# A change to a kernel

A Trainium2 kernel in raw Bass. Each change is traced through the code before it is run; then its result is given, and at the end why.

## The inputs

From the reference program:

~~~python
kernel_name = 'mk_gnn_ffn_d2_gnn_r8_8d4dd6'
~~~

The reference program's inputs, by name, type and shape:

~~~text
x: float32 [6250, 256]
src: int32 [206250]
dst: int32 [206250]
edge_attr_3: float32 [206250, 3]
L0_gnn_W: float32 [256, 256]
L0_gnn_a_src: float32 [8, 32]
L0_gnn_a_dst: float32 [8, 32]
L0_gnn_edge_W: float32 [256, 3]
L0_gnn_edge_b: float32 [256]
L0_gnn_bias: float32 [256]
L0_ffn_Wr: float32 [256, 8]
L0_ffn_br: float32 [8]
L0_ffn_ln_g: float32 [8, 256]
L0_ffn_ln_b: float32 [8, 256]
L0_ffn_W1: float32 [8, 256, 1024]
L0_ffn_b1: float32 [8, 1024]
L0_ffn_W2: float32 [8, 1024, 256]
L0_ffn_b2: float32 [8, 256]
L1_gnn_W: float32 [256, 256]
L1_gnn_attn_l: float32 [1, 8, 32]
L1_gnn_attn_r: float32 [1, 8, 32]
L1_gnn_bias: float32 [256]
L1_ffn_gate_w: float32 [256, 8]
L1_ffn_gate_b: float32 [8]
L1_ffn_w1: float32 [8, 256, 1024]
L1_ffn_b1: float32 [8, 1024]
L1_ffn_w2: float32 [8, 1024, 256]
L1_ffn_b2: float32 [8, 256]
~~~

## The kernel

This version passes the check below. Parts that the changes do not touch are left out, as marked.

~~~python
from contextlib import ExitStack
import numpy as np
import concourse.bass as bass
from concourse import mybir
F32 = mybir.dt.float32
BF16 = mybir.dt.bfloat16
I32 = mybir.dt.int32
ALU = mybir.AluOpType
ACT = mybir.ActivationFunctionType
AX_X = mybir.AxisListType.X
P = 128
N, D, E = 6250, 256, 206250
HEADS, DH = 8, 32
NT = -(-N // P)
NP = NT * P
# ... lines 16 to 32 stand in the diff
EPS = 1e-5
ROW = D + HEADS
PAIRS = 9
K_ENC = PAIRS * 4
def semaphores(nc, ctx, prefix):
# ... lines 38 to 41 left out
    def sem(name):
        taken.append(nc.alloc_semaphore(prefix + name))
        return taken[-1]
    ctx.callback(retire)
    return sem
def hold(eng, sem, value, passed):
    eng.wait_ge(sem, value)
    eng.sem_inc(passed, 1)
def plan_phase(nc, io, dr):
    with ExitStack() as ctx:
        sb = lambda n, s, d: ctx.enter_context(nc.sbuf_tensor("pl_" + n, s, d))
        ps = lambda n, s: ctx.enter_context(nc.psum_tensor("pl_" + n, s, F32))
        sem = semaphores(nc, ctx, "pl_")
        dst_i = sb("dst_i", [P, EC], I32)
        src_i = sb("src_i", [P, EC], I32)
        dst_f = sb("dst_f", [P, EC], F32)
        pmax = sb("pmax", [P, EC], F32)
        smin = sb("smin", [P, EC], F32)
        attr = sb("attr", [P, EC, 3], F32)
        rest = sb("rest", [P, 3, EC], F32)
# ... lines 62 to 101 stand in the diff
            nc.gpsimd.memset(ident[:, :], 0.0).then_inc(s_const, 1)
            nc.gpsimd.memset(upper[:, :], 1.0).then_inc(s_const, 1)
            nc.gpsimd.memset(allone[:, :], 1.0).then_inc(s_const, 1)
            pool.wait_ge(s_const, 3)
            nc.gpsimd.affine_select(out=ident[:, :], in_=ident[:, :], compare_op=ALU.not_equal, fill=1.0, base=0,
                                    pattern=[[-1, P]], channel_multiplier=1).then_inc(s_const, 1)
            nc.gpsimd.affine_select(out=upper[:, :], in_=upper[:, :], compare_op=ALU.is_ge, fill=0.0, base=0,
# ... lines 109 to 127 stand in the diff
            with pool.Fori(0, tiles) as u:
                hold(pool, s_bt, u * 2 + 1, s_go)
                pool.indirect_dma_start(winb[:, :], None, dr["win"][:, :],
# ... lines 131 to 152 stand in the diff
            tiles = sp.value_load(nbi[0:1, 1:2], min_val=1, max_val=MAXB // P)
            with sp.Fori(0, tiles) as u:
# ... lines 155 to 187 stand in the diff
            pe.wait_ge(s_cum, 1)
            for t in range(WT):
                mm = nc.tensor.matmul(pb[:, t * P:(t + 1) * P], cum[:, t:t + 1].to_broadcast([P, P]), ident[:, :],
                                      start=True, stop=True)
            mm.then_inc(s_pe, 1)
        @block.vector
        def _(v):
            steps = [0]
            def done(ins):
# ... lines 197 to 210 stand in the diff
            done(nc.vector.tensor_copy(ends[:, 0:1], pmax[:, EC - 1:EC]))
            nc.vector.tensor_copy(ends[:, 1:2], smin[:, 0:1]).then_inc(s_ends, 1)
            v.wait_ge(s_pe, 1)
            done(nc.vector.memset(erow[:, :, :], -1.0))
            done(nc.vector.memset(erow[0:1, 3, :], float(PAD_DST)))
            done(nc.vector.tensor_copy(erow[0:1, 0, 0:P], pt[0:1, 0:P]))
            done(nc.vector.tensor_copy(erow[0:1, 1, 0:P], pt[0:1, P:2 * P]))
            done(nc.vector.tensor_tensor_scan(erow[0:1, 2, 1:P + 1], erow[0:1, 0, 0:P], erow[0:1, 0, 0:P], -1.0, ALU.max, ALU.max))
            nc.vector.tensor_tensor_scan(erow[0:1, 3, P - 2::-1], erow[0:1, 1, P - 1:0:-1], erow[0:1, 1, P - 1:0:-1],
                                         float(PAD_DST), ALU.min, ALU.min).then_inc(s_scan, 1)
            v.wait_ge(s_pe, 2)
# ... lines 222 to 307 stand in the diff
        sb = lambda n, s, d: ctx.enter_context(nc.sbuf_tensor(f"n{layer}_" + n, s, d))
        ps = lambda n, s: ctx.enter_context(nc.psum_tensor(f"n{layer}_" + n, s, F32))
        sem = semaphores(nc, ctx, f"n{layer}_")
        U = 7
# ... lines 312 to 323 left out
        ident = sb("ident", [P, P], F32)
# ... lines 325 to 329 left out
        row = sb("row", [P, U, ROW], F32)
        wcol = sb("wcol", [P, U, HEADS, 2], F32)
        ps_x = ps("ps_x", [P, 2, 512])
        ps_h = ps("ps_h", [P, 2, 512])
        ps_t = ps("ps_t", [P, 2, 512])
        ps_a = ps("ps_a", [P, 2, 512])
        s_x = [sem(f"x{c}") for c in range(U)]
        s_w, s_const, s_zero, s_stat, s_var, s_std, s_xn, s_chain = (sem(n) for n in ("w", "const", "zero", "stat", "var", "std", "xn", "chain"))
        s_wt, s_wts, s_amat, s_xt, s_xts, s_h, s_hts, s_hrow, s_a, s_acp, s_pass, s_passp, s_xg, s_pa = (
            sem(n) for n in ("wt", "wts", "amat", "xt", "xts", "h", "hts", "hrow", "a", "acp", "pass", "passp", "xg", "pa"))
# ... lines 340 to 343 left out
        left = lambda i, k: i * U + (k + 1 if k else 2)
# ... lines 345 to 464 left out
            def done(ins):
                steps[0] += 1
                ins.then_inc(s_chain, 1)
                v.wait_ge(s_chain, steps[0])
# ... lines 469 to 514 left out
def edge_phase(nc, io, dr, layer):
    first = layer == 0
    with ExitStack() as ctx:
        sb = lambda n, s, d: ctx.enter_context(nc.sbuf_tensor(f"e{layer}_" + n, s, d))
        ps = lambda n, s: ctx.enter_context(nc.psum_tensor(f"e{layer}_" + n, s, F32))
        sem = semaphores(nc, ctx, f"e{layer}_")
        ident = sb("ident", [P, P], F32)
# ... lines 522 to 528 left out
        wc = sb("wc", [P, UN, 2], F32)
        nf = sb("nf", [P, UN], F32)
        htw = sb("htw", [P, UN, 2, WIN], F32)
        at = sb("at", [K_ENC, UN, BE], BF16)
        rows = sb("rows", [P, UN, CH, ROW], F32)
        arep = sb("arep", [P, 2, CH, WIN, HEADS], F32)
        encr = sb("encr", [P, 2, 2, BE], F32)
        bd = sb("bd", [P, 2, 2, P], F32)
        mask = sb("mask", [P, 2, BE], F32)
# ... lines 538 to 540 left out
        prob = sb("prob", [P, 2, BE], F32)
        pt = sb("pt", [P, 2, CH * P], F32)
# ... lines 543 to 548 left out
        dia = sb("dia", [P, HEADS, DH], F32)
        dg = sb("dg", [P, DH], F32)
        acc = sb("acc", [P, DH], F32)
        res = sb("res", [P, UN, DH], F32)
        nbi = sb("nbi", [1, 4], I32)
        tab = sb("tab", [1, 2 * UN, 2], I32)
        w_st = sb("w_st", [4, D], F32)
# ... lines 556 to 564 stand in the diff
        s_rows = [sem(f"rows{k}") for k in range(UN)]
        s_enc, s_relu, s_bd, s_s, s_a, s_lk, s_exp, s_t, s_pt, s_o, s_fin, s_out = (
            sem(n) for n in ("enc", "relu", "bd", "s", "a", "lk", "exp", "t", "pt", "o", "fin", "out"))
        s_rep, s_tab = sem("rep"), sem("tab")
# ... lines 569 to 578 stand in the diff
        block = ctx.enter_context(nc.Block())
        @block.sync
        def _(sp):
            sp.dma_start(nbi[0:1, :], dr["nblk"][:, :]).then_inc(s_nb, 16)
            if first:
                with nc.allow_non_contiguous_dma(reason="a 256 x 3 matrix transposed, once"):
                    sp.dma_start(w_st[0:3, :], io["L0_gnn_edge_W"].rearrange("o c -> c o")).then_inc(s_w, 16)
                sp.dma_start(w_st[3:4, :], io["L0_gnn_edge_b"].rearrange("(a o) -> a o", a=1)).then_inc(s_w, 16)
# ... lines 587 to 589 left out
                        sp.dma_start(w_enc[12 * k + 4 * i:12 * k + 4 * i + 4, :], w_part[:, k, :]).then_inc(s_we, 16)
            def fetch(step):
                sp.dma_start(tab[0:1, :, :].rearrange("a r c -> a (r c)"),
# ... lines 593 to 615 stand in the diff
            sp.sem_inc(s_out, 16 * UN)
            steps = steps_of(sp)
            with sp.Fori(0, steps) as i:
# ... lines 619 to 629 left out
        def _(pool):
            nc.gpsimd.memset(ident[:, :], 0.0).then_inc(s_const, 1)
            nc.gpsimd.memset(hmask[:, :, :], 1.0).then_inc(s_const, 1)
            pool.wait_ge(s_const, 2)
            nc.gpsimd.affine_select(out=ident[:, :], in_=ident[:, :], compare_op=ALU.not_equal, fill=1.0, base=0,
                                    pattern=[[-1, P]], channel_multiplier=1).then_inc(s_const, 1)
            nc.gpsimd.affine_select(out=hmask[:, :, :], in_=hmask[:, :, :], compare_op=ALU.is_ge, fill=0.0, base=0,
                                    pattern=[[P, 2], [-DH, HEADS]], channel_multiplier=1).then_inc(s_const, 1)
# ... lines 638 to 647 left out
            for k in range(UN):
                pool.wait_ge(s_load[k], n_load)
                for j in range(CH):
                    pool.indirect_dma_start(rows[0:CK, k, j, :], None, dr["table"][:, :],
                                            bass.IndirectOffsetOnAxis(idx[0:CK, k, j:j + 1], 0)).then_inc(s_rows[k], 16)
# ... lines 653 to 657 left out
            for k in range(UN):
                hold(pool, s_rows[k], steps * (16 * CH) + 16 * CH, s_pg)
        @block.tensor
        def _(pe):
            pe.wait_ge(s_const, 7)
            if first:
                pe.wait_ge(s_we, 16 * 9)
            pe.sem_inc(s_o, 1)
            def enc(b, k, turns, half):
# ... lines 667 to 695 stand in the diff
                hold(pe, s_fin, b + 1, s_pp)
                for j in range(CH):
                    mm = nc.tensor.matmul(ps_o[:, p, 0:D], pt[0:CK, p, j * P:(j + 1) * P], rows[0:CK, k, j, 0:D],
                                          start=(j == 0), stop=(j == CH - 1))
                mm.then_inc(s_o, 1)
            def encs(b):
                for half in range(2):
                    if first:
                        enc(b, b, 0, half)
# ... lines 705 to 729 left out
        def _(act):
            act.sem_inc(s_relu, 1)
            act.sem_inc(s_pt, 1)
            def relu(b, p, half):
# ... lines 734 to 740 stand in the diff
                    hold(act, s_s, b - 1, s_pa)
                nc.scalar.copy(arep[0:CK, p, :, :, :], rows[0:CK, k, :, D:ROW].unsqueeze(2).to_broadcast([CK, CH, WIN, HEADS])).then_inc(s_rep, 1)
            def copy_t(b, p):
# ... lines 744 to 750 stand in the diff
                nc.scalar.activation(prob[:, p, :], lk[:, p, :], ACT.Exp, bias=negm[:, k:k + 1],
                                     accum_out=denb[:, k:k + 1]).then_inc(s_exp, 1)
            def relus(b, p):
                for half in range(2):
                    if first:
                        relu(b, p, half)
# ... lines 757 to 778 left out
        def _(v):
# ... lines 780 to 801 left out
            v.sem_inc(s_a, 1)
            v.sem_inc(s_fin, 2)
            def diagonal(k, turns, p):
                hold(v, s_load[k], turns * n_load + n_load, s_pv)
                for half in range(2):
                    ins = nc.vector.tensor_tensor(bd[:, p, half, :].rearrange("p (t h) -> p t h", h=HEADS),
                                                  htw[:, k, half, :].unsqueeze(2).to_broadcast([P, WIN, HEADS]),
                                                  hmask[:, half, :].unsqueeze(1).to_broadcast([P, WIN, HEADS]), ALU.mult)
                ins.then_inc(s_bd, 1)
            FIN, SCO = 6, 6
            def counted(base):
                n = [0]
                def did(ins):
                    ins.then_inc(s_v, 1)
                    n[0] += 1
                    return base + n[0]
                return n, did
            def need(count):
                hold(v, s_v, count, s_pv)
# ... lines 821 to 828 stand in the diff
                                            own[:, :].unsqueeze(2).to_broadcast([P, HEADS, DH]), ALU.mult))
                return did(nc.vector.scalar_tensor_tensor(den[:, 0:1], den[:, 0:1], corr[:, k:k + 1], denb[:, k:k + 1], ALU.mult, ALU.add))
            def sums_b(c_den, did):
# ... lines 832 to 838 left out
            def sums_d(b, c_acc, k):
                need(c_acc)
                hold(v, s_out, b * 16 + 16, s_pv)
                nc.vector.tensor_scalar(res[:, k, :], acc[:, :], den[:, 2:3], None, ALU.mult).then_inc(s_fin, 1)
# ... lines 843 to 845 left out
            def step(b, k, turns, p, base, sums):
# ... lines 847 to 852 left out
                if inside:
                    c_pos = sums_b(c_den, did)
                else:
# ... lines 856 to 862 stand in the diff
                if behind:
                    diagonal(kn, turns if k + 1 < UN else turns + 1, 1 - p)
                hold(v, s_a, b + 2, s_pv)
                c_mx = did(nc.vector.tensor_scalar(mx[:, 1:2], mx[:, 0:1], wc[:, k, 1:2], -1.0, ALU.add, ALU.mult))
                c_z = did(nc.vector.tensor_scalar(z[:, :], x[:, :], wc[:, k, 1:2], 0.2, ALU.add, ALU.mult))
                need(c_mx)
                did(nc.vector.tensor_tensor(nmo[:, k:k + 1], negm[:, kp:kp + 1], nf[:, k:k + 1], ALU.subtract))
# ... lines 870 to 895 left out
TB = 256
SUB = TB // P
EXP, FF = 8, 1024
FC = FF // P
DC = D // P
# ... lines 901 to 905 left out
def ffn_phases(nc, io, dr, layer, src, out):
# ... lines 907 to 915 left out
    with ExitStack() as outer:
# ... lines 917 to 932 left out
            ident = sb("ident", [P, P], F32)
            upper = sb("upper", [P, P], F32)
            allone = sb("allone", [P, P], F32)
# ... lines 936 to 949 left out
            valid = sb("valid", [P, NT], F32)
            c1 = sb("c1", [P, 10, NT], F32)
# ... lines 952 to 1059 left out
                def done(ins):
                    steps[0] += 1
                    ins.then_inc(s_chain, 1)
                    v.wait_ge(s_chain, steps[0])
                def tt(o, a, b, op):
                    done(nc.vector.tensor_tensor(o, a, b, op))
                def ts(o, a, s1, s2, *ops):
                    done(nc.vector.tensor_scalar(o, a, s1, s2, *ops))
# ... lines 1068 to 1194 left out
            ident = sb("ident", [P, P], F32)
# ... lines 1196 to 1203 left out
            hT = sb("hT", [P, 2, FC, TB], F32)
# ... lines 1205 to 1314 left out
        with ExitStack() as ctx:
# ... lines 1316 to 1320 left out
            part = sb("part", [P, R, D], F32)
# ... lines 1322 to 1333 left out
            def _(v):
# ... lines 1335 to 1337 left out
                with v.Fori(0, NT // R) as i:
# ... lines 1339 to 1351 left out
                    if not first:
# ... lines 1353 to 1355 left out
                        nc.vector.tensor_scalar(flag[:, 2, :, :], part[:, :, :], -FMAX, None, ALU.is_lt).then_inc(s_fl, 1)
                        for n in range(3):
                            hold(v, s_fl, i * 4 + (n + 1), s_pv)
                            nc.vector.copy_predicated(part[:, :, :], flag[:, n, :, :],
                                                      zero[:, n, :].unsqueeze(1).to_broadcast([P, R, D])).then_inc(s_fl, 1)
                        hold(v, s_fl, i * 4 + 4, s_pv)
                        rows = xs[:, bass.ds(i * R, R), :]
                        nc.vector.tensor_tensor(rows, rows, part[:, :, :], ALU.add).then_inc(s_res, R)
                        hold(v, s_res, i * R + R, s_pv)
            @block.sync
            def _(sp):
                rest = N - (NT - 1) * P
                for c in range(R):
                    sp.wait_ge(s_res, (c + 1) * R)
                    n = R if first or c < R - 1 else R - 1
                    sp.dma_start(out[c * R * P:(c * R + n) * P, :].rearrange("(t p) d -> p t d", p=P),
                                 xs[:, c * R:c * R + n, :]).then_inc(s_out, 16)
                if not first:
                    sp.dma_start(out[(NT - 1) * P:N, :], xs[0:rest, NT - 1, :]).then_inc(s_out, 16)
# ... lines 1375 to 1382 stand in the diff
                            ("xb", [(max_blocks(2) + 4) * TB + 2 * P, D], F32), ("yb", [(max_blocks(2) + 4) * TB + 2 * P, D], F32)):
        dr[name] = nc.dram_tensor("sc_" + name, shape, dt).ap()
    return dr
def build(nc, io, out):
    dr = scratch(nc)
    plan_phase(nc, io, dr)
    node_phase(nc, io, dr, 0)
    edge_phase(nc, io, dr, 0)
# ... lines 1391 to 1398 left out
def kernel(**inputs):
# ... lines 1400 to 1402 left out
    arrays, io = {}, {}
# ... lines 1404 to 1406 left out
        io[name] = nc.dram_tensor(f"in_{name}_dram", a.shape, mybir.dt.from_np(a.dtype), kind="ExternalInput").ap()
# ... lines 1408 to 1411 left out
~~~

## The check

Each version is built for the chip and then run in the instruction-level simulator with its race detector on. The run must end, and the outputs must be finite and agree with the reference within bounds. A version can fail by a data race, a semaphore race, a deadlock, NaN or inf, wrong values, a read of memory that it has not written, or a refusal by the build. The simulator fills memory that was never written with NaN and refuses most reads of bytes that still belong to an earlier tile. The race detector takes semaphore waits and drains, with what follows from them, as order. Queue order serves between TensorE's matmuls and transposes, except in the row-tile case below; on another engine it does not order a compute instruction's write after an earlier compute instruction's read, whatever the distance. It also counts as data races, when nothing orders them, two engines on one PSUM bank and 32-partition quadrant, reads included; two matmuls from different row tiles of one tiling mode into one bank and quadrant; and two Pool instructions in which different Q7 cores both read or both write the same 16 partitions, the cores being counted from each operand's start partition. A wait on an engine's compute instruction covers its earlier compute instructions. Most reads of SBUF or PSUM bytes last written under another tensor's name are refused, padding included.

## Change 1, to the kernel above

~~~diff
--- before.py
+++ after.py
@@ -16,17 +16,22 @@
 EC = -(-E // P)
 E_LAST = E - (P - 1) * EC
 WIN = P // HEADS
-NW = -(-N // WIN)
-WT = -(-(NW + 1) // P)
-MEAN = -(-E * WIN // N)
-CH = -(-(MEAN + 2 * int(MEAN ** 0.5)) // P)
+STEP = 484
+NI = -(-E // STEP)
+IT = -(-NI // P)
+MAXW = NI + -(-N // WIN)
+WT = -(-(MAXW + 1) // P)
+RB = 256
+NR = P * EC // RB
+CH = 4
 CK = P
 BE = CH * CK
 UN = 6
 TAIL = BE * (UN + 6)
 EP = P * EC + TAIL
-MAXB = NW * (-(-E // BE)) + P * 2
+MAXB = MAXW * (-(-E // BE)) + P * 2
 MAXB = -(-MAXB // P) * P
+PARTS = 12
 PAD_DST = 100000
 MASKED = -1.0e30
 FLOOR = -1.0e20
@@ -62,40 +67,51 @@
         part = sb("part", [P, 3, 3, EC], BF16)
         ones = sb("ones", [P, 2, EC], BF16)
         tail_i = sb("tail_i", [2, TAIL], I32)
-        tail_b = sb("tail_b", [12, TAIL], BF16)
+        tail_b = sb("tail_b", [PARTS, TAIL], BF16)
+        zpad = sb("zpad", [NP - N, D], F32)
         ident = sb("ident", [P, P], F32)
         upper = sb("upper", [P, P], F32)
         allone = sb("allone", [P, P], F32)
         ends = sb("ends", [P, 4], F32)
         erow = sb("erow", [1, 4, P + 1], F32)
-        bnd = sb("bnd", [P, 2, P], F32)
+        brow = sb("brow", [1, 2, NR], F32)
+        vg = sb("vg", [P, 2, IT], F32)
+        iv = sb("iv", [P, 3, IT], F32)
+        offi = sb("offi", [P, IT], F32)
+        irow = sb("irow", [P, 4, IT * P], F32)
+        jcol = sb("jcol", [P, WT], F32)
+        wv = sb("wv", [P, 3, WT], F32)
         thr = sb("thr", [P, 2, WT], F32)
         cnt = sb("cnt", [P, 2, WT], F32)
         rix = sb("rix", [P, 2, WT], I32)
-        rows = sb("rows", [P, 2, EC], F32)
-        junk = sb("junk", [P, EC], F32)
+        found = sb("found", [P, 4, RB], F32)
+        junk = sb("junk", [P, 1024], F32)
         lohi = sb("lohi", [P, 2, WT], F32)
         nb = sb("nb", [P, 4, WT], F32)
         valid = sb("valid", [P, WT], F32)
         cum = sb("cum", [P, WT], F32)
         off = sb("off", [P, WT], F32)
-        win = sb("win", [P, WT, 2], F32)
+        win = sb("win", [P, WT, 3], F32)
         cumrow = sb("cumrow", [P, WT * P], F32)
         bcol = sb("bcol", [P, 1], F32)
         bw = sb("bw", [P, 6], F32)
         bwi = sb("bwi", [P, 2], I32)
         wi = sb("wi", [P, 1], I32)
-        winb = sb("winb", [P, 2], F32)
+        winb = sb("winb", [P, 3], F32)
         nbf = sb("nbf", [1, 4], F32)
         nbi = sb("nbi", [1, 4], I32)
         pt = ps("pt", [P, 512])
-        pb = ps("pb", [P, 512])
+        pb = ps("pb", [P, 1024])
         pc = ps("pc", [P, 512])
+        pn = ps("pn", [P, 2, 1024])
         s_in, s_attr, s_pad, s_const, s_pe, s_tab = (sem(n) for n in ("in", "attr", "pad", "const", "pe", "tab"))
-        s_out, s_row, s_wq, s_wg, s_bt = (sem(n) for n in ("out", "row", "wq", "wg", "bt"))
-        s_pass, s_split = sem("pass"), sem("split")
+        s_out, s_row, s_wq, s_bt, s_rix, s_zp = (sem(n) for n in ("out", "row", "wq", "bt", "rix", "zp"))
+        s_pass, s_split, s_rest, s_bl, s_grid = (sem(n) for n in ("pass", "split", "rest", "bl", "grid"))
         s_win, s_go, s_cp, s_step, s_chain, s_tile = (sem(n) for n in ("win", "go", "cp", "step", "chain", "tile"))
-        s_ends, s_scan, s_final, s_parts, s_nb, s_cum, s_blk = (sem(n) for n in ("ends", "scan", "final", "parts", "nb", "cum", "blk"))
+        s_ends, s_scan, s_final, s_iv, s_cumi, s_nb, s_cum, s_blk = (
+            sem(n) for n in ("ends", "scan", "final", "iv", "cumi", "nb", "cum", "blk"))
+        s_wg = [sem(f"wg{k}") for k in range(4)]
+        full = NI // P
         block = ctx.enter_context(nc.Block())
         @block.gpsimd
         def _(pool):
@@ -109,19 +125,25 @@
                                     pattern=[[1, P]], channel_multiplier=-1).then_inc(s_const, 1)
             nc.gpsimd.iota(bcol[:, :], pattern=[[0, 1]], base=0, channel_multiplier=1,
                            allow_small_or_imprecise_dtypes=True).then_inc(s_const, 1)
-            for s in range(2):
-                nc.gpsimd.iota(thr[:, s, :], pattern=[[WIN * P, WT]], base=WIN * s, channel_multiplier=WIN,
-                               allow_small_or_imprecise_dtypes=True).then_inc(s_const, 1)
-            pool.wait_ge(s_row, 1)
+            nc.gpsimd.iota(jcol[:, :], pattern=[[P, WT]], base=0, channel_multiplier=1,
+                           allow_small_or_imprecise_dtypes=True).then_inc(s_const, 1)
+            pool.wait_ge(s_attr, 32)
+            pool.wait_ge(s_split, 1)
+            nc.gpsimd.tensor_tensor(rest[:, :, :], attr[:, :, :].rearrange("p e c -> p c e"), part[:, 0, :, :],
+                                    ALU.subtract).then_inc(s_rest, 1)
+            pool.wait_ge(s_rest, 1)
+            pool.wait_ge(s_split, 2)
+            nc.gpsimd.tensor_tensor(rest[:, :, :], rest[:, :, :], part[:, 1, :, :], ALU.subtract).then_inc(s_rest, 1)
             pool.wait_ge(s_out, 32)
             for s in range(2):
+                pool.wait_ge(s_rix, s + 1)
                 for t in range(WT):
                     k = s * WT + t
-                    if k:
-                        pool.wait_ge(s_cp, k)
-                    pool.indirect_dma_start(rows[:, 0, :], None, (dr["pmax"] if s == 0 else dr["smin"])[:, :],
-                                            bass.IndirectOffsetOnAxis(rix[:, s, t:t + 1], 0)).then_inc(s_wg, 16)
-                    pool.wait_ge(s_wg, 16 * (k + 1))
+                    if k >= 4:
+                        pool.wait_ge(s_cp, k - 3)
+                    pool.indirect_dma_start(found[:, k % 4, :], None,
+                                            (dr["pmax"] if s == 0 else dr["smin"]).rearrange("(r k) -> r k", k=RB),
+                                            bass.IndirectOffsetOnAxis(rix[:, s, t:t + 1], 0)).then_inc(s_wg[k % 4], 16)
             pool.wait_ge(s_win, 16)
             pool.wait_ge(s_step, 1)
             tiles = pool.value_load(nbi[0:1, 1:2], min_val=1, max_val=MAXB // P)
@@ -131,22 +153,35 @@
                                         bass.IndirectOffsetOnAxis(wi[:, 0:1], 0)).then_inc(s_wq, 16)
         @block.sync
         def _(sp):
-            for tile, name, pad in ((dst_i, "dst", s_pad), (src_i, "src", s_pad)):
-                sp.wait_ge(s_pad, 3)
-                v = io[name]
-                sp.dma_start(tile[0:P - 1, :], v[0:(P - 1) * EC].rearrange("(p e) -> p e", p=P - 1)).then_inc(s_in, 16)
-                sp.dma_start(tile[P - 1:P, 0:E_LAST], v[(P - 1) * EC:E].rearrange("(p e) -> p e", p=1)).then_inc(s_in, 16)
+            sp.wait_ge(s_pad, 1)
+            v = io["dst"]
+            sp.dma_start(dst_i[0:P - 1, :], v[0:(P - 1) * EC].rearrange("(p e) -> p e", p=P - 1)).then_inc(s_in, 16)
+            sp.dma_start(dst_i[P - 1:P, 0:E_LAST], v[(P - 1) * EC:E].rearrange("(p e) -> p e", p=1)).then_inc(s_in, 16)
+            sp.wait_ge(s_pad, 3)
             v = io["edge_attr_3"]
             sp.dma_start(attr[0:P - 1, :, :], v[0:(P - 1) * EC, :].rearrange("(p e) c -> p e c", p=P - 1)).then_inc(s_attr, 16)
             sp.dma_start(attr[P - 1:P, 0:E_LAST, :], v[(P - 1) * EC:E, :].rearrange("(p e) c -> p e c", p=1)).then_inc(s_attr, 16)
-            sp.wait_ge(s_in, 64)
-            sp.wait_ge(s_pad, 6)
+            v = io["src"]
+            sp.dma_start(src_i[0:P - 1, :], v[0:(P - 1) * EC].rearrange("(p e) -> p e", p=P - 1)).then_inc(s_bl, 16)
+            sp.dma_start(src_i[P - 1:P, 0:E_LAST], v[(P - 1) * EC:E].rearrange("(p e) -> p e", p=1)).then_inc(s_bl, 16)
+            sp.wait_ge(s_final, 1)
+            sp.dma_start(dr["pmax"].rearrange("(p e) -> p e", p=P), pmax[:, :]).then_inc(s_out, 16)
+            sp.dma_start(dr["smin"].rearrange("(p e) -> p e", p=P), smin[:, :]).then_inc(s_out, 16)
+            sp.wait_ge(s_out, 32)
+            sp.wait_ge(s_zp, 2)
+            with nc.allow_non_contiguous_dma(reason="every STEP-th and every RB-th word of a sorted list, once"):
+                for s in range(2):
+                    sp.dma_start(vg[:, s, 0:full], dr["pmax"][s * STEP:s * STEP + full * P * STEP:STEP].rearrange("(t p) -> p t", p=P)).then_inc(s_grid, 16)
+                    left = dr["pmax"][(full * P + s) * STEP:E:STEP]
+                    sp.dma_start(vg[0:left.shape[0], s, full:full + 1], left.rearrange("(p e) -> p e", e=1)).then_inc(s_grid, 16)
+                for s, name in ((0, "pmax"), (1, "smin")):
+                    sp.dma_start(brow[0:1, s, :], dr[name][RB - 1:P * EC:RB].rearrange("(a r) -> a r", a=1)).then_inc(s_grid, 16)
+            sp.wait_ge(s_in, 32)
+            sp.wait_ge(s_bl, 32)
             for tile, name, r in ((dst_i, "dstp", 0), (src_i, "srcp", 1)):
                 sp.dma_start(dr[name][0:P * EC].rearrange("(p e) -> p e", p=P), tile[:, :]).then_inc(s_tab, 16)
                 sp.dma_start(dr[name][P * EC:EP].rearrange("(p e) -> p e", p=1), tail_i[0:1, :]).then_inc(s_tab, 16)
-            sp.wait_ge(s_final, 1)
-            sp.dma_start(dr["pmax"][:, :], pmax[:, :]).then_inc(s_out, 16)
-            sp.dma_start(dr["smin"][:, :], smin[:, :]).then_inc(s_out, 16)
+            sp.dma_start(dr["agg"][N:NP, :], zpad[:, :]).then_inc(s_tab, 16)
             sp.wait_ge(s_step, 1)
             sp.dma_start(dr["win"].rearrange("(t p) c -> p t c", p=P), win[:, :, :]).then_inc(s_win, 16)
             sp.dma_start(dr["nblk"][:, :], nbi[0:1, :]).then_inc(s_tab, 16)
@@ -155,33 +190,51 @@
                 hold(sp, s_bt, u * 2 + 2, s_pass)
                 sp.dma_start(dr["blk"][bass.ds(u * P, P), :], bwi[:, :]).then_inc(s_row, 16)
                 sp.dma_start(dr["blkf"][bass.ds(u * P, P), :], bw[:, 5:6]).then_inc(s_row, 16)
-                sp.wait_ge(s_row, u * 32 + 33)
+                sp.wait_ge(s_row, u * 32 + 32)
                 sp.sem_inc(s_blk, 1)
-            sp.wait_ge(s_tab, 16 * (5 + 39))
+            sp.wait_ge(s_tab, 16 * (6 + 13))
         @block.scalar
         def _(act):
-            act.wait_ge(s_parts, 1)
-            act.wait_ge(s_cp, 2 * WT)
-            for k in range(3):
-                for i in range(3):
-                    for c in range(3):
-                        act.dma_start(dr["attrp"][12 * k + 4 * i + c, 0:P * EC].rearrange("(p e) -> p e", p=P),
-                                     part[:, i, c, :]).then_inc(s_tab, 16)
-                    act.dma_start(dr["attrp"][12 * k + 4 * i + 3, 0:P * EC].rearrange("(p e) -> p e", p=P),
-                                 ones[:, 0 if i == 0 else 1, :]).then_inc(s_tab, 16)
-                act.dma_start(dr["attrp"][12 * k:12 * k + 12, P * EC:EP], tail_b[:, :]).then_inc(s_tab, 16)
+            act.wait_ge(s_attr, 32)
+            nc.scalar.copy(part[:, 0, :, :], attr[:, :, :].rearrange("p e c -> p c e")).then_inc(s_split, 1)
+            for i in range(1, 3):
+                act.wait_ge(s_rest, i)
+                nc.scalar.copy(part[:, i, :, :], rest[:, :, :]).then_inc(s_split, 1)
+            act.wait_ge(s_pad, 7)
+            act.wait_ge(s_split, 3)
+            for i in range(3):
+                for c in range(3):
+                    act.dma_start(dr["attrp"][4 * i + c, 0:P * EC].rearrange("(p e) -> p e", p=P), part[:, i, c, :]).then_inc(s_tab, 16)
+                act.dma_start(dr["attrp"][4 * i + 3, 0:P * EC].rearrange("(p e) -> p e", p=P),
+                              ones[:, 0 if i == 0 else 1, :]).then_inc(s_tab, 16)
+            act.dma_start(dr["attrp"][:, P * EC:EP], tail_b[:, :]).then_inc(s_tab, 16)
         @block.tensor
         def _(pe):
-            pe.wait_ge(s_const, 8)
+            pe.wait_ge(s_const, 7)
             pe.wait_ge(s_ends, 1)
             nc.tensor.transpose(pt[0:1, 0:P], ends[:, 0:1], ident[:, :])
             nc.tensor.transpose(pt[0:1, P:2 * P], ends[:, 1:2], ident[:, :]).then_inc(s_pe, 1)
             pe.wait_ge(s_scan, 1)
             nc.tensor.matmul(pb[:, 0:1], erow[0:1, 2, 0:P], allone[0:1, 0:1], start=True, stop=True)
             nc.tensor.matmul(pb[:, 1:2], erow[0:1, 3, 0:P], allone[0:1, 0:1], start=True, stop=True).then_inc(s_pe, 1)
-            pe.wait_ge(s_final, 1)
-            nc.tensor.matmul(pc[:, 0:P], ends[:, 2:3].to_broadcast([P, P]), ident[:, :], start=True, stop=True)
-            nc.tensor.matmul(pc[:, P:2 * P], ends[:, 3:4].to_broadcast([P, P]), ident[:, :], start=True, stop=True).then_inc(s_pe, 1)
+            pe.wait_ge(s_grid, 16 * 6)
+            for s in range(2):
+                for c in range(0, NR, 512):
+                    mm = nc.tensor.matmul(pn[:, s, c:min(c + 512, NR)], allone[0:1, :], brow[0:1, s, c:min(c + 512, NR)],
+                                          start=True, stop=True)
+            mm.then_inc(s_pe, 1)
+            pe.wait_ge(s_iv, 1)
+            nc.tensor.matmul(pt[:, 0:IT], upper[:, :], iv[:, 1, :], start=True, stop=True)
+            nc.tensor.matmul(pt[:, 8:8 + IT], allone[:, :], iv[:, 1, :], start=True, stop=True).then_inc(s_pe, 1)
+            for r in range(2):
+                for t in range(IT):
+                    mm = nc.tensor.matmul(pb[:, r * 512 + t * P:r * 512 + (t + 1) * P], iv[:, r, t:t + 1].to_broadcast([P, P]), ident[:, :],
+                                          start=True, stop=True)
+            mm.then_inc(s_pe, 1)
+            pe.wait_ge(s_cumi, 1)
+            for t in range(IT):
+                mm = nc.tensor.matmul(pc[:, t * P:(t + 1) * P], iv[:, 2, t:t + 1].to_broadcast([P, P]), ident[:, :], start=True, stop=True)
+            mm.then_inc(s_pe, 1)
             pe.wait_ge(s_nb, 1)
             nc.tensor.matmul(pt[:, 0:WT], upper[:, :], nb[:, 3, :], start=True, stop=True)
             nc.tensor.matmul(pt[:, 8:8 + WT], allone[:, :], nb[:, 3, :], start=True, stop=True).then_inc(s_pe, 1)
@@ -197,14 +250,24 @@
                 steps[0] += 1
                 ins.then_inc(s_chain, 1)
                 v.wait_ge(s_chain, steps[0])
+            def tt(o, a, b, op):
+                done(nc.vector.tensor_tensor(o, a, b, op))
+            def ts(o, a, s1, s2, *ops):
+                done(nc.vector.tensor_scalar(o, a, s1, s2, *ops))
+            def whole(o, i, m, a):
+                ts(o, i, m, a, ALU.mult, ALU.add)
+                ts(o, o, 8388608.0, None, ALU.add)
+                ts(o, o, -8388608.0, None, ALU.add)
             nc.vector.memset(dst_i[:, :], PAD_DST).then_inc(s_pad, 1)
             nc.vector.memset(src_i[:, :], 0).then_inc(s_pad, 1)
             nc.vector.memset(attr[:, :, :], 0.0).then_inc(s_pad, 1)
             nc.vector.memset(tail_i[:, :], 0).then_inc(s_pad, 1)
             nc.vector.memset(tail_b[:, :], 0.0).then_inc(s_pad, 1)
             nc.vector.memset(ones[:, 0, :], 1.0).then_inc(s_pad, 1)
-            done(nc.vector.memset(ones[:, 1, :], 0.0))
-            v.wait_ge(s_in, 64)
+            nc.vector.memset(ones[:, 1, :], 0.0).then_inc(s_pad, 1)
+            nc.vector.memset(zpad[:, :], 0.0).then_inc(s_zp, 1)
+            nc.vector.memset(vg[:, :, :], float(N)).then_inc(s_zp, 1)
+            v.wait_ge(s_in, 32)
             done(nc.vector.tensor_copy(dst_f[:, :], dst_i[:, :]))
             done(nc.vector.tensor_tensor_scan(pmax[:, :], dst_f[:, :], dst_f[:, :], -1.0, ALU.max, ALU.max))
             done(nc.vector.tensor_tensor_scan(smin[:, ::-1], dst_f[:, ::-1], dst_f[:, ::-1], float(PAD_DST), ALU.min, ALU.min))
@@ -222,86 +285,95 @@
             done(nc.vector.tensor_copy(bw[:, 0:2], pb[:, 0:2]))
             done(nc.vector.tensor_scalar(pmax[:, :], pmax[:, :], bw[:, 0:1], None, ALU.max))
             done(nc.vector.tensor_scalar(smin[:, :], smin[:, :], bw[:, 1:2], None, ALU.min))
-            done(nc.vector.tensor_copy(ends[:, 2:3], pmax[:, EC - 1:EC]))
-            nc.vector.tensor_copy(ends[:, 3:4], smin[:, EC - 1:EC]).then_inc(s_final, 1)
-            v.wait_ge(s_pe, 3)
-            v.wait_ge(s_const, 8)
-            done(nc.vector.tensor_copy(bnd[:, 0, :], pc[:, 0:P]))
-            done(nc.vector.tensor_copy(bnd[:, 1, :], pc[:, P:2 * P]))
+            v.sem_inc(s_final, 1)
+            v.wait_ge(s_grid, 16 * 6)
+            ts(vg[:, :, :], vg[:, :, :], float(N), None, ALU.min)
+            done(nc.vector.memset(vg[0:1, 0, 0:1], 0.0))
+            tt(iv[:, 0, :], vg[:, 1, :], vg[:, 0, :], ALU.subtract)
+            whole(iv[:, 1, :], iv[:, 0, :], 1.0 / WIN, 0.5 - 0.5 / WIN)
+            v.sem_inc(s_iv, 1)
+            v.wait_ge(s_pe, 4)
+            done(nc.vector.memset(offi[:, 0:1], 0.0))
+            for t in range(1, IT):
+                tt(offi[:, t:t + 1], offi[:, t - 1:t], pt[:, 7 + t:8 + t], ALU.add)
+            tt(iv[:, 2, :], offi[:, :], pt[:, 0:IT], ALU.add)
+            v.sem_inc(s_cumi, 1)
+            v.wait_ge(s_pe, 5)
+            done(nc.vector.tensor_copy(irow[:, 0:2, :], pb[:, :].rearrange("p (r n) -> p r n", r=2)[:, :, 0:IT * P]))
+            v.wait_ge(s_pe, 6)
+            done(nc.vector.tensor_copy(irow[:, 2, :], pc[:, 0:IT * P]))
+            tt(irow[:, 3, :], irow[:, 2, :], irow[:, 1, :], ALU.subtract)
+            v.wait_ge(s_const, 7)
+            for t in range(WT):
+                for n, upto, of in ((0, 2, 0), (1, 2, 1), (2, 3, 0)):
+                    done(nc.vector.scalar_tensor_tensor(junk[:, 0:IT * P], irow[:, upto, :], jcol[:, t:t + 1], irow[:, of, :],
+                                                        ALU.is_le, ALU.mult, accum_out=wv[:, n, t:t + 1]))
+            tt(wv[:, 1, :], jcol[:, :], wv[:, 1, :], ALU.subtract)
+            done(nc.vector.scalar_tensor_tensor(thr[:, 0, :], wv[:, 1, :], float(WIN), wv[:, 0, :], ALU.mult, ALU.add))
+            ts(thr[:, 0, :], thr[:, 0, :], float(N), None, ALU.min)
+            done(nc.vector.scalar_tensor_tensor(thr[:, 1, :], thr[:, 0, :], float(WIN), wv[:, 2, :], ALU.add, ALU.min))
             for s in range(2):
                 for t in range(WT):
-                    done(nc.vector.tensor_scalar(junk[:, 0:P], bnd[:, s, :], thr[:, s, t:t + 1], 0.0, ALU.is_lt, ALU.add,
+                    done(nc.vector.tensor_scalar(junk[:, 0:NR], pn[:, s, 0:NR], thr[:, s, t:t + 1], 0.0, ALU.is_lt, ALU.add,
                                                  accum_out=cnt[:, s, t:t + 1]))
-            done(nc.vector.tensor_scalar(cnt[:, :, :], cnt[:, :, :], float(P - 1), None, ALU.min))
-            nc.vector.tensor_copy(rix[:, :, :], cnt[:, :, :]).then_inc(s_row, 1)
-            at = attr[:, :, :].rearrange("p e c -> p c e")
-            v.wait_ge(s_attr, 32)
-            def split(n):
-                if n < 5:
-                    if n:
-                        v.wait_ge(s_split, n)
-                    if n % 2 == 0:
-                        ins = nc.vector.tensor_copy(part[:, n // 2, :, :], at if n == 0 else rest[:, :, :])
-                    else:
-                        ins = nc.vector.tensor_tensor(rest[:, :, :], at if n == 1 else rest[:, :, :], part[:, n // 2, :, :], ALU.subtract)
-                    ins.then_inc(s_split if n < 4 else s_parts, 1)
-            assert 2 * WT >= 5
+                ts(cnt[:, s, :], cnt[:, s, :], float(NR - 1), None, ALU.min)
+                nc.vector.tensor_copy(rix[:, s, :], cnt[:, s, :]).then_inc(s_rix, 1)
             for s in range(2):
                 for t in range(WT):
-                    split(s * WT + t)
-                    v.wait_ge(s_wg, 16 * (s * WT + t + 1))
-                    nc.vector.tensor_scalar(junk[:, :], rows[:, 0, :], thr[:, s, t:t + 1], 0.0, ALU.is_lt, ALU.add,
+                    k = s * WT + t
+                    v.wait_ge(s_wg[k % 4], 16 * (k // 4 + 1))
+                    nc.vector.tensor_scalar(junk[:, 0:RB], found[:, k % 4, :], thr[:, s, t:t + 1], 0.0, ALU.is_lt, ALU.add,
                                             accum_out=lohi[:, s, t:t + 1]).then_inc(s_cp, 1)
             v.wait_ge(s_cp, 2 * WT)
-            done(nc.vector.scalar_tensor_tensor(lohi[:, :, :], cnt[:, :, :], float(EC), lohi[:, :, :], ALU.mult, ALU.add))
-            done(nc.vector.tensor_tensor(nb[:, 0, :], lohi[:, 1, :], lohi[:, 0, :], ALU.subtract))
-            done(nc.vector.tensor_scalar(nb[:, 1, :], nb[:, 0, :], 1.0 / BE, 0.5 - 0.5 / BE, ALU.mult, ALU.add))
-            done(nc.vector.tensor_scalar(nb[:, 2, :], nb[:, 1, :], 8388608.0, None, ALU.add))
-            done(nc.vector.tensor_scalar(nb[:, 2, :], nb[:, 2, :], -8388608.0, 1.0, ALU.add, ALU.max))
-            done(nc.vector.tensor_scalar(valid[:, :], thr[:, 0, :], float(WIN * NW), None, ALU.is_lt))
+            done(nc.vector.scalar_tensor_tensor(lohi[:, :, :], cnt[:, :, :], float(RB), lohi[:, :, :], ALU.mult, ALU.add))
+            tt(nb[:, 0, :], lohi[:, 1, :], lohi[:, 0, :], ALU.subtract)
+            ts(nb[:, 1, :], nb[:, 0, :], 1.0 / BE, 0.5 - 0.5 / BE, ALU.mult, ALU.add)
+            ts(nb[:, 2, :], nb[:, 1, :], 8388608.0, None, ALU.add)
+            ts(nb[:, 2, :], nb[:, 2, :], -8388608.0, 1.0, ALU.add, ALU.max)
+            ts(valid[:, :], thr[:, 0, :], float(N), None, ALU.is_lt)
             nc.vector.tensor_tensor(nb[:, 3, :], nb[:, 2, :], valid[:, :], ALU.mult).then_inc(s_nb, 1)
             v.wait_ge(s_nb, 1)
-            v.wait_ge(s_pe, 4)
+            v.wait_ge(s_pe, 7)
             done(nc.vector.memset(off[:, 0:1], 0.0))
             for t in range(1, WT):
-                done(nc.vector.tensor_tensor(off[:, t:t + 1], off[:, t - 1:t], pt[:, 7 + t:8 + t], ALU.add))
-            done(nc.vector.tensor_tensor(cum[:, :], off[:, :], pt[:, 0:WT], ALU.add))
+                tt(off[:, t:t + 1], off[:, t - 1:t], pt[:, 7 + t:8 + t], ALU.add)
+            tt(cum[:, :], off[:, :], pt[:, 0:WT], ALU.add)
+            v.sem_inc(s_cum, 1)
             done(nc.vector.tensor_copy(win[:, :, 0], lohi[:, 0, :]))
-            done(nc.vector.tensor_tensor(win[:, :, 1], cum[:, :], nb[:, 3, :], ALU.subtract))
-            v.sem_inc(s_cum, 1)
-            v.wait_ge(s_pe, 5)
+            tt(win[:, :, 1], cum[:, :], nb[:, 3, :], ALU.subtract)
+            done(nc.vector.tensor_copy(win[:, :, 2], thr[:, 0, :]))
+            v.wait_ge(s_pe, 8)
             done(nc.vector.tensor_copy(cumrow[:, :], pb[:, 0:WT * P]))
             last = cumrow[0:1, WT * P - 1:WT * P]
-            rnd = lambda o, i, m, a: (done(nc.vector.tensor_scalar(o, i, m, a, ALU.mult, ALU.add)),
-                                      done(nc.vector.tensor_scalar(o, o, 8388608.0, None, ALU.add)),
-                                      done(nc.vector.tensor_scalar(o, o, -8388608.0, None, ALU.add)))
-            rnd(nbf[0:1, 0:1], last, 1.0 / UN, 0.5 - 0.5 / UN - 2.0 / UN)
-            rnd(nbf[0:1, 1:2], last, 1.0 / P, 0.5 - 0.5 / P + (UN + 5.0) / P)
+            whole(nbf[0:1, 0:1], last, 1.0 / UN, 0.5 - 0.5 / UN - 2.0 / UN)
+            whole(nbf[0:1, 1:2], last, 1.0 / P, 0.5 - 0.5 / P + (UN + 5.0) / P)
             done(nc.vector.tensor_copy(nbf[0:1, 2:3], last))
             done(nc.vector.tensor_copy(nbf[0:1, 3:4], last))
             done(nc.vector.tensor_copy(nbi[0:1, :], nbf[0:1, :]))
             v.sem_inc(s_step, 1)
             tiles = v.value_load(nbi[0:1, 1:2], min_val=1, max_val=MAXB // P)
-            K = 8
+            K = 9
             with v.Fori(0, tiles) as u:
                 nc.vector.tensor_scalar(junk[:, 0:WT * P], cumrow[:, :], bcol[:, 0:1], 0.0, ALU.is_le, ALU.add,
                                         accum_out=bw[:, 2:3]).then_inc(s_tile, 1)
                 v.wait_ge(s_tile, u * K + 1)
-                nc.vector.tensor_scalar(bw[:, 2:3], bw[:, 2:3], float(NW), None, ALU.min).then_inc(s_tile, 1)
+                nc.vector.tensor_scalar(bw[:, 2:3], bw[:, 2:3], float(WT * P - 1), None, ALU.min).then_inc(s_tile, 1)
                 v.wait_ge(s_tile, u * K + 2)
                 nc.vector.tensor_copy(wi[:, :], bw[:, 2:3]).then_inc(s_bt, 1)
                 v.wait_ge(s_wq, u * 16 + 16)
                 nc.vector.tensor_tensor(bw[:, 3:4], bcol[:, 0:1], winb[:, 1:2], ALU.subtract).then_inc(s_tile, 1)
-                v.wait_ge(s_tile, u * K + 3)
+                nc.vector.tensor_copy(bwi[:, 0:1], winb[:, 2:3]).then_inc(s_tile, 1)
+                v.wait_ge(s_tile, u * K + 4)
                 nc.vector.scalar_tensor_tensor(bw[:, 4:5], bw[:, 3:4], float(BE), winb[:, 0:1], ALU.mult, ALU.add).then_inc(s_tile, 1)
                 nc.vector.tensor_scalar(bw[:, 5:6], bw[:, 3:4], 0.0, MASKED, ALU.is_equal, ALU.mult).then_inc(s_tile, 1)
-                nc.vector.tensor_copy(bwi[:, 0:1], bw[:, 2:3]).then_inc(s_tile, 1)
                 v.wait_ge(s_tile, u * K + 6)
                 nc.vector.tensor_copy(bwi[:, 1:2], bw[:, 4:5]).then_inc(s_tile, 1)
                 nc.vector.tensor_scalar(bcol[:, 0:1], bcol[:, 0:1], float(P), None, ALU.add).then_inc(s_tile, 1)
                 v.wait_ge(s_tile, u * K + 8)
                 v.sem_inc(s_bt, 1)
                 v.wait_ge(s_blk, u + 1)
+                nc.vector.memset(bw[:, 2:3], 0.0).then_inc(s_tile, 1)
+                v.wait_ge(s_tile, u * K + 9)
 def node_phase(nc, io, dr, layer):
     first = layer == 0
     with ExitStack() as ctx:
@@ -556,9 +628,9 @@
         w_rest = sb("w_rest", [4, D], F32)
         w_part = sb("w_part", [4, 3, D], BF16)
         w_enc = sb("w_enc", [K_ENC, D], BF16)
-        ps_e = ps("ps_e", [P, 1024])
-        ps_s = ps("ps_s", [P, 1024])
-        ps_t = ps("ps_t", [P, 1024])
+        ps_e = ps("ps_e", [P, 2, 512])
+        ps_s = ps("ps_s", [P, 2, 512])
+        ps_t = ps("ps_t", [P, 2, 512])
         ps_o = ps("ps_o", [P, 2, 512])
         s_nb, s_const, s_w, s_wp, s_we, s_init = (sem(n) for n in ("nb", "const", "w", "wp", "we", "init"))
         s_load = [sem(f"load{k}") for k in range(UN)]
@@ -569,10 +641,6 @@
         s_v, s_pv, s_pp, s_pa, s_ps, s_pg = (sem(n) for n in ("v", "pv", "pp", "pa", "ps", "pg"))
         n_load = 16 * (6 if first else 4)
         MAXS = MAXB // UN - 2
-        def chunks(row):
-            return row.rearrange("p (j e) -> p j e", j=CH)
-        def banked(t):
-            return t[:, 0:CH * P].rearrange("p (j e) -> p j e", j=CH)[:, :, 0:CK]
         def steps_of(eng):
             eng.wait_ge(s_nb, 16)
             return eng.value_load(nbi[0:1, 0:1], min_val=1, max_val=MAXS)
@@ -593,23 +661,21 @@
                              dr["blk"][bass.ds(step * UN, 2 * UN), :].rearrange("(a r) c -> a (r c)", a=1)).then_inc(s_tab, 16)
                 hold(sp, s_tab, step * 16 + 16, s_ps)
             def load(b, k, r):
-                w = sp.value_load(tab[0:1, r, 0:1], min_val=0, max_val=NW)
+                n = sp.value_load(tab[0:1, r, 0:1], min_val=0, max_val=N)
                 e = sp.value_load(tab[0:1, r, 1:2], min_val=0, max_val=EP - BE)
                 with nc.allow_non_contiguous_dma(reason="a chunk holds consecutive edges, one to a partition"):
                     sp.dma_start(idx[0:CK, k, :], dr["srcp"][bass.ds(e, BE)].rearrange("(j p) -> p j", j=CH)).then_inc(s_load[k], 16)
                 sp.dma_start(dstb[:, k, :], dr["dstp"][bass.ds(e, BE)].partition_broadcast(P)).then_inc(s_load[k], 16)
-                sp.dma_start(wc[:, k, :], dr["wcol"].rearrange("(w t) (h c) -> w (t h) c", t=WIN, c=2)[bass.ds(w, 1), :, :]
-                             .rearrange("a p c -> (a p) c")).then_inc(s_load[k], 16)
+                sp.dma_start(wc[:, k, :], dr["wcol"][bass.ds(n, WIN), :].rearrange("t (h c) -> (t h) c", c=2)).then_inc(s_load[k], 16)
                 sp.dma_start(nf[:, k:k + 1], dr["blkf"][bass.ds(b, 1), 0:1].rearrange("a c -> (a c)").partition_broadcast(P)).then_inc(s_load[k], 16)
                 if first:
-                    sp.dma_start(at[:, k, :], dr["attrp"][:, bass.ds(e, BE)]).then_inc(s_load[k], 16)
-                    sp.dma_start(htw[:, k, :, :], dr["hT"].rearrange("(c p) n -> p c n", p=P)[:, :, bass.ds(w * WIN, WIN)]).then_inc(s_load[k], 16)
+                    sp.dma_start(at[:, k, :], dr["attrp"][:, bass.ds(e, BE)].unsqueeze(0).to_broadcast([3, PARTS, BE])).then_inc(s_load[k], 16)
+                    sp.dma_start(htw[:, k, :, :], dr["hT"].rearrange("(c p) n -> p c n", p=P)[:, :, bass.ds(n, WIN)]).then_inc(s_load[k], 16)
             def store(b, k):
-                w = sp.value_load(tab[0:1, k, 0:1], min_val=0, max_val=NW)
+                n = sp.value_load(tab[0:1, k, 0:1], min_val=0, max_val=N)
                 hold(sp, s_out, b * 16 + 16 * UN, s_ps)
                 hold(sp, s_fin, b + 3, s_ps)
-                sp.dma_start(dr["agg"].rearrange("(w t) (h c) -> w (t h) c", t=WIN, c=DH)[bass.ds(w, 1), :, :]
-                             .rearrange("a p c -> (a p) c"), res[:, k, :]).then_inc(s_out, 16)
+                sp.dma_start(dr["agg"][bass.ds(n, WIN), :].rearrange("t (h c) -> (t h) c", c=DH), res[:, k, :]).then_inc(s_out, 16)
             fetch(0)
             for k in range(UN):
                 load(k, k, k)
@@ -667,29 +733,26 @@
                 if half == 0:
                     hold(pe, s_load[k], turns * n_load + n_load, s_pp)
                 hold(pe, s_relu, b * 2 + (half + 1), s_pp)
-                cols = at[:, k, :].rearrange("k (j p) -> k j p", j=CH)
                 lhs = w_enc[:, half * P:(half + 1) * P]
-                nc.tensor.matmul(banked(ps_e)[:, 0:4, :], lhs, cols[:, 0:4, :], start=True, stop=True)
-                nc.tensor.matmul(banked(ps_e)[:, 4, :], lhs, cols[:, 4, :], start=True, stop=True).then_inc(s_enc, 1)
+                nc.tensor.matmul(ps_e[:, half, :], lhs, at[:, k, :], start=True, stop=True).then_inc(s_enc, 1)
             def score(b, p):
                 hold(pe, s_a, b + 1, s_pp)
                 if first:
                     hold(pe, s_bd, b + 1, s_pp)
                     for half in range(2):
                         hold(pe, s_relu, b * 2 + (half + 2), s_pp)
-                        for c0, c1 in ((0, 4), (4, CH)):
-                            nc.tensor.matmul(banked(ps_s)[:, c0:c1, :], bd[:, p, half, :], chunks(encr[:, p, half, :])[:, c0:c1, :],
-                                             start=(half == 0), stop=False, skip_group_check=True)
+                        nc.tensor.matmul(ps_s[:, p, :], bd[:, p, half, :], encr[:, p, half, :],
+                                         start=(half == 0), stop=False, skip_group_check=True)
                 hold(pe, s_rep, b + 1, s_pp)
                 for j in range(CH):
-                    mm = nc.tensor.matmul(banked(ps_s)[:, j, :], arep[0:CK, p, j, :, :].rearrange("p t h -> p (t h)"),
+                    mm = nc.tensor.matmul(ps_s[:, p, j * CK:(j + 1) * CK], arep[0:CK, p, j, :, :].rearrange("p t h -> p (t h)"),
                                           ident[0:CK, 0:CK], start=not first, stop=True, skip_group_check=True)
                 mm.then_inc(s_s, 1)
             def turn(b, p):
                 hold(pe, s_exp, b + 1, s_pp)
                 hold(pe, s_pt, b + 1, s_pp)
                 for j in range(CH):
-                    mm = nc.tensor.transpose(ps_t[0:CK, j * P:(j + 1) * P], prob[:, p, j * CK:(j + 1) * CK], ident[:, :])
+                    mm = nc.tensor.transpose(ps_t[:, p, j * P:(j + 1) * P], prob[:, p, j * CK:(j + 1) * CK], ident[:, :])
                 mm.then_inc(s_t, 1)
             def total(b, k, p):
                 hold(pe, s_pt, b + 2, s_pp)
@@ -734,7 +797,7 @@
                 hold(act, s_enc, b * 2 + (half + 1), s_pa)
                 if not isinstance(b, int) and half == 0:
                     hold(act, s_s, b - 1, s_pa)
-                nc.scalar.activation(chunks(encr[:, p, half, :]), banked(ps_e), ACT.Relu).then_inc(s_relu, 1)
+                nc.scalar.activation(encr[:, p, half, :], ps_e[:, half, :], ACT.Relu).then_inc(s_relu, 1)
             def repeat(b, k, turns, p):
                 hold(act, s_rows[k], turns * (16 * CH) + 16 * CH, s_pa)
                 if not isinstance(b, int):
@@ -744,7 +807,7 @@
                 hold(act, s_t, b + 1, s_pa)
                 if not isinstance(b, int):
                     hold(act, s_o, b, s_pa)
-                nc.scalar.copy(pt[0:CK, p, :], ps_t[0:CK, 0:CH * P]).then_inc(s_pt, 1)
+                nc.scalar.copy(pt[:, p, :], ps_t[:, p, :]).then_inc(s_pt, 1)
             def weights(b, p, k):
                 hold(act, s_lk, b + 1, s_pa)
                 nc.scalar.activation(corr[:, k:k + 1], nmo[:, k:k + 1], ACT.Exp, bias=negm[:, k:k + 1], scale=-1.0)
@@ -821,8 +884,6 @@
             def masks(k, turns, p):
                 hold(v, s_load[k], turns * n_load + n_load, s_pv)
                 return nc.vector.tensor_scalar(mask[:, p, :], dstb[:, k, :], wc[:, k, 0:1], MASKED, ALU.not_equal, ALU.mult)
-            def by_chunk(row):
-                return row.rearrange("p (j e) -> p j e", j=CH)
             def sums_a(b, p, k, did):
                 hold(v, s_o, b + 2, s_pv)
                 did(nc.vector.tensor_tensor(dia[:, :, :], ps_o[:, p, 0:D].rearrange("p (h c) -> p h c", h=HEADS),
@@ -856,7 +917,7 @@
                     need(base)
                 hold(v, s_s, b + 1, s_pv)
                 nc.vector.tensor_tensor_reduce(
-                    out=chunks(x[:, :]), in0=banked(ps_s), in1=by_chunk(mask[:, p, :]), scale=1.0, scalar=3.0 * MASKED,
+                    out=x[:, :], in0=ps_s[:, p, :], in1=mask[:, p, :], scale=1.0, scalar=3.0 * MASKED,
                     op0=ALU.add, op1=ALU.max, accum_out=mx[:, 0:1]).then_inc(s_a, 1)
                 if inside:
                     c_acc = sums_c(c_pos, kf, did)
@@ -1375,8 +1436,8 @@
                 sp.wait_ge(s_out, 16 * R + (0 if first else 16))
 def scratch(nc):
     dr = {}
-    for name, shape, dt in (("pmax", [P, EC], F32), ("smin", [P, EC], F32), ("win", [WT * P, 2], F32), ("nblk", [1, 4], I32),
-                            ("dstp", [EP], I32), ("srcp", [EP], I32), ("attrp", [K_ENC, EP], BF16),
+    for name, shape, dt in (("pmax", [P * EC], F32), ("smin", [P * EC], F32), ("win", [WT * P, 3], F32), ("nblk", [1, 4], I32),
+                            ("dstp", [EP], I32), ("srcp", [EP], I32), ("attrp", [PARTS, EP], BF16),
                             ("blk", [MAXB, 2], I32), ("blkf", [MAXB, 1], F32),
                             ("table", [NP, ROW], F32), ("wcol", [NP, 2 * HEADS], F32), ("hT", [D, NP], F32),
                             ("agg", [NP, D], F32), ("x2", [NP, D], F32),
~~~

### Trace

1. Hunks in order.
 - Constants: E=206250, EC=1612, STEP=484, NI=427, IT=4, MAXW=427+391=818, WT=7, RB=256, NR=206336/256=806, CH 5→4, BE=512, PARTS=12.
 - Plan buffers: zpad, brow, vg, iv, irow, wv, found added; bnd and rows dropped; pb 1024, pn [P,2,1024].
 - Plan pool: jcol iota, two subtractions into `rest`, four-slot gather on `s_wg[0..3]`.
 - Plan sync: loads split over s_in/s_bl, grid reads on s_grid, zpad store, s_row count 32.
 - Plan scalar: bf16 splitting, 13 stores.
 - Plan tensor: s_pe now reaches 8.
 - Plan vector: interval arithmetic, gathered counts, Fori with K=9.
 - Edge: ps_e, ps_s, ps_t become [P,2,512]; chunk helpers go; load/store index nodes n; `at` is loaded by a broadcast.
 - Scratch shapes follow.

2. Space. PSUM in plan: pt 1 + pb 2 + pc 1 + pn 4 = 8 banks. Edge: 2+2+2+2 = 8. Plan SBUF: five EC words 32240, attr and rest 38688, part 29016, ones 6448, tails 36864, brow 6448, irow 8192, found and junk 8192, cumrow 3584, the rest under 6 KiB. That is near 175 KB against about 208 KiB, so it fits.

3. Constant semaphores. Pool increments s_const by 3 memsets, 2 selects, bcol and jcol: 7, matching `pe.wait_ge(s_const, 7)`. s_pad reaches 7 with `ones[:, 1, :]`, and act waits 7. tail_i is the fourth memset while sync waits 3; but sync then passes `s_final`, raised after chained vector instructions that follow tail_i. This is ordered.

4. Splitting. act copies part 0 (s_split 1); pool writes rest (s_rest 1); act copies part 1 (s_split 2); pool waits s_rest 1 and s_split 2 before overwriting rest; act waits s_rest 2. Each read of rest precedes its overwrite through a wait. No cycle. All pool operands start at partition 0 and lie in SBUF.

5. Grid reads. full=3. `pmax[s*484 : s*484+185856 : 484]` has 384 elements. left is 43 for s=0 and 42 for s=1, so interval 426 keeps N as its end, from the memset that `s_zp, 2` covers. brow reads indices 255, 511, ..., 206335: 806. Four plus two DMAs give 96, the value waited. The stores to pmax and smin are waited with `s_out, 32`.

6. PSUM order. pt is copied by vector before s_scan; PE writes it again after s_iv. pb[:,0:2] is read under done before s_final; PE reuses pb after s_iv. irow is copied before s_cumi's successors end, and cumrow's pb write waits s_cum, later still. While vector reads pt after s_pe 4, PE writes pb; while it reads pb after 5, PE may write only pc. pn is read after 6, which covers 3. Each matmul output remains within one 512-word bank. No collision.

7. Window values. iv1 = round(d/16+0.46875): d=0 gives 0, 1 gives 1, 16 gives 1, 17 gives 2. For window j, wv0 sums differences with inclusive count ≤ j (the interval's start), wv1 the windows before, wv2 its end. thr0 = start+16*(j−before), capped at N; thr1 = min(thr0+16, end). Beyond the last window both are N and valid is 0. Since at most 818 of 896 entries are real, entry 895 is a dummy.

8. Gathers. k=0..13. For k=4 pool waits s_cp 1, so slot 0 was read; for k=13, s_cp 10, slot 1 last used by k=9. Vector waits 16*(k//4+1) on its own slot's semaphore, so two flights never share a count. The row found and `lohi = cnt*256 + count` are right; N gives 805*256+170 = 206250.

9. Does `junk[:, 0:RB]` race with itself? Formerly gather k waited s_cp k, so vector k+1 followed k. Now k+1 can start with only s_cp k−2 implied. These are two writes by VectorE, nothing reads junk, accum_out columns are distinct, and `v.wait_ge(s_cp, 2 * WT)` precedes the next use. The check names a write after a read as unordered by queue; here no read exists. The Trainium skill's DVE page describes stale reads after writes, not swapped writes. The suspicion remains as residual risk, not as an established failure.

10. Tile loop. s_tile increments: count, min, subtract, bwi0, scale, flag, bwi1, bcol, memset = 9 = K. Waits 1, 2, 4, 6, 8, 9 fit. The memset of bw[:,2:3] follows the wi copy through s_bt, the pool DMA and s_wq. s_row gains 32 per trip; the vector increment that explained 33 is gone. bwi is rewritten only after s_blk u+1.

11. s_tab: sync 4+1+1 = 6, act 9+3+1 = 13; the wait is 16*19. Correct.

12. Edge stores overlap: a short window writes 16 rows, including rows of the next. `hold(sp, s_out, b * 16 + 16 * UN, s_ps)` with the initial 16*UN makes store b follow store b−1, so the next window's result lands last. Last node start 6250 + 16 = 6266 ≤ 6272; zpad covers the remaining rows up to 6272. Edges outside a node's window are masked by dst against wc.

13. e bound: steps = ceil((last−2)/6), so loads reach at most last+8: 206250+4096 = 210346 ≤ EP−BE = 211968.

14. `at` load: destination [36,512], source [3,12,512] with a zero step. Row a*12+4i+c matches the former layout, and the DMA page allows a repeated source. Element counts agree; whether the builder insists on equal ranks is not shown. n_load stays 6.

15. Edge PSUM. encs write half 0 and 1 to separate banks, with the old relu waits still stronger. Score p waits s_a b+1, so the other bank's reads are over too. Scores of the first layer clear once per half-0 matmul over 512 columns and then add; in the other layer each chunk is a single write, so clearing bits harms no sum. Transposes fill 4*128 = 512 and copy_t takes all 512.

16. Weighing. Counts, bounds, banks and window arithmetic close. The open risks are the unread junk writes of step 9 and the rank difference of step 14; neither is shown to fail. The riskiest new access, the overlapping agg store, is closed by the s_out hold. Forecast: it should pass, with a data race the main alternative.

Verdict before the run: it passes the check (chance of passing: 62 in 100).

### Result

The version failed with a data race.

~~~text
RaceCondition: Single-core race (core 0)
WRITE(pl_junk) without proper synchronization with prior op WRITE(pl_junk) which is DVE instruction #81, but this WRITE is only synchronized with DVE instructions through #79.
Prior Instruction I-445 : DVE TensorScalarPtr wait:S[pl_wg0]>=16 out=[dt.float32@pl_junk_set:[[1024, 128], [1, 256]], dt.float32@pl_lohi_set:[[14, 128], [1, 1]]] in=[dt.float32@pl_found_set:[[1024, 128], [1, 256]], dt.float32@pl_thr_set:[[14, 128], [1, 1]], 0] op0=AluOpType.is_lt reverse0=False op1=AluOpType.add reverse1=False apply_transpose=False is_tensor_scalar_addr=False is_scalar_tensor_tensor=False is_tensor_tensor_scan=False negate_second_output=False  update:S[pl_cp]++1
Current Instruction I-447 : DVE TensorScalarPtr wait:S[pl_wg1]>=16 out=[dt.float32@pl_junk_set:[[1024, 128], [1, 256]], dt.float32@pl_lohi_set+1:[[14, 128], [1, 1]]] in=[dt.float32@pl_found_set+256:[[1024, 128], [1, 256]], dt.float32@pl_thr_set+1:[[14, 128], [1, 1]], 0] op0=AluOpType.is_lt reverse0=False op1=AluOpType.add reverse1=False apply_transpose=False is_tensor_scalar_addr=False is_scalar_tensor_tensor=False is_tensor_tensor_scan=False negate_second_output=False  update:S[pl_cp]++1
~~~

## Trying a fix

Step 9 found this fault: I-445 (k=0, DVE #81) and I-447 (k=1) both write `junk[:, 0:RB]`, but `s_wg[1]` gives order only through #79. Each count needs `s_cp` at k first; the shared scratch then stays as it is.

~~~diff
--- before.py
+++ after.py
@@ -322,4 +322,6 @@
                 for t in range(WT):
                     k = s * WT + t
+                    if k:
+                        v.wait_ge(s_cp, k)
                     v.wait_ge(s_wg[k % 4], 16 * (k // 4 + 1))
                     nc.vector.tensor_scalar(junk[:, 0:RB], found[:, k % 4, :], thr[:, s, t:t + 1], 0.0, ALU.is_lt, ALU.add,
~~~

Count k now starts only after counts 0 to k-1 have completed, so every write of `junk` is ordered. The waits need only earlier Vector instructions and cannot close a cycle with Pool's `s_cp` wait at k-3, so the four gathers stay in flight. No space or increment is added. The build already accepted the `at` broadcast; what remains is a fault later in the run, above all in the edge phase. Chance of passing: 77 in 100.

The patched version passed the check.

The run confirms that with `v.wait_ge(s_cp, k)` the check finds no fault (not run on a chip). The patch adds the missing order and keeps the four-slot gather ring. One reading in the try is false: "`s_wg[1]` gives order only through #79". Gather 1 follows only the first `rix` copy; the bound comes from the later `ts(cnt[:, s, :]` with s=1, whose `done` waits on `s_chain`.

## Why change 1 failed

The rule that decides is the check's: waits and drains, with what follows from them, make order, and between compute instructions queue order serves only for TensorE's matmuls and transposes, except in the row-tile case. Two writes of the same bytes on VectorE therefore need a wait or a drain, or order that follows from one, between them, even where nothing reads the bytes.

Before the change the pool waited `s_cp` at k before gather k, so the wait on that gather also carried the order of the counts.

On a chip, junk is never read there and the lohi columns are distinct, so whatever order the junk writes land in leaves the result the same (not run). Only the checker objects.

The trace in hindsight. Step 9 met the exact pair, and its bound is right: count k+1 implies only `s_cp` k−2, which for k+1 from 1 to 3 is zero or less and so gives no order after an earlier count. It closed wrongly by reading the check's phrase about a write after an earlier read as the whole rule, although between compute instructions the check grants queue order only to TensorE's matmuls and transposes. Setting the new `if k >= 4:` beside the old `if k:` showed the lost order. The remark about a residual risk then went into a forecast of passing, which step 16 repeated; the rank difference of step 14, weighed there beside it, stopped neither the build nor the patched version.

To carry over. When a single gather buffer becomes a ring, check every scratch output the consumer still writes each trip, such as `junk`: the old wait for the previous consumer may have been all that ordered those writes on VectorE.
